# A change to a kernel

A Trainium2 kernel in raw Bass. Each change is traced through the code before it is run; then its result is given, and at the end why.

## The inputs

The reference program's inputs, by name, type and shape:

~~~text
x: float32 [6250, 256]
src: int32 [100000]
dst: int32 [100000]
edge_attr_8: float32 [100000, 8]
edge_type_8: int32 [100000]
L0_gnn_Wq: float32 [256, 256]
L0_gnn_Wk: float32 [256, 256]
L0_gnn_Wv: float32 [256, 256]
L0_gnn_Wo: float32 [256, 256]
L0_ffn_W1: float32 [256, 1024]
L0_ffn_b1: float32 [1024]
L0_ffn_Wg: float32 [1024, 8]
L0_ffn_bg: float32 [8]
L0_ffn_Wd: float32 [8, 1024, 256]
L0_ffn_bd: float32 [8, 256]
L1_gnn_W: float32 [8, 256, 256]
L1_gnn_attn_src: float32 [8, 32]
L1_gnn_attn_dst: float32 [8, 32]
L1_ffn_router_w: float32 [8, 256]
L1_ffn_w1: float32 [8, 256, 256]
L1_ffn_b1: float32 [8, 256]
L1_ffn_w2: float32 [8, 256, 256]
L1_ffn_b2: float32 [8, 256]
~~~

## The kernel

This version passes the check below. Parts that the changes do not touch are left out, as marked.

~~~python
from contextlib import ExitStack
import concourse.bass as bass
from concourse import mybir
ALU = mybir.AluOpType
ACT = mybir.ActivationFunctionType
AX = mybir.AxisListType
F32 = mybir.dt.float32
BF16 = mybir.dt.bfloat16
I32 = mybir.dt.int32
U32 = mybir.dt.uint32
P = 128
N, FEAT, HEADS = 6250, 256, 8
DH = FEAT // HEADS
E = 100000
RELS = 8
# ... lines 16 to 23 left out
IT = 16
# ... lines 25 to 39 left out
NUMC = FEAT + HEADS
# ... lines 41 to 90 left out
def shared(nc, ctx, m):
# ... lines 92 to 101 left out
    m.block_of = sb("block_of", [1, SPAD], I32)
# ... lines 103 to 107 left out
def has(t, count):
    return not isinstance(t, int) or 0 <= t < count
def need(eng, sem, value):
    if not isinstance(value, int) or value > 0:
        eng.wait_ge(sem, value)
# ... lines 113 to 124 left out
def attention_layer(nc, m, d):
    FLOOR = -1e38
    G = ITS
# ... lines 128 to 133 left out
    SUMS = 2
    ROW = 2 * FEAT + HEADS
    assert BANKS == RING and PAIRS % BANKS == 2
    with ExitStack() as ctx:
        s = sems(nc, m, "attn", "staged far masks turned turned_sb q_rows product reduced st_turned biased scan rows row_sums rows_l "
                 "cols most neg exp w_turned w_copied rows_f fac_in fac_out fac_less factor rescaled rescale weighted moved sums added "
# ... lines 140 to 162 left out
        TP = [ctx.enter_context(nc.psum_tensor(f"attn_TP{i}", [P, 1024], BF16)) for i in range(2)]
        QP = [ctx.enter_context(nc.psum_tensor(f"attn_QP{i}", [P, 2 * FEAT], F32)) for i in range(BANKS)]
        CH = ctx.enter_context(nc.psum_tensor("attn_CH", [P, 512], F32))
        SP = [ctx.enter_context(nc.psum_tensor(f"attn_SP{i}", [P, 512], F32)) for i in range(SUMS)]
        T, W = CH[:, 0:P], CH[:, P:2 * P]
        row_f, row_l = CH[0:1, 2 * P:3 * P], CH[0:1, 3 * P:4 * P]
        col_f, col_l, pfac = CH[:, P:P + 1], CH[:, P + 1:P + 2], CH[:, 2 * P:2 * P + HEADS]
        query = lambda blk: m.node[:, bass.ds(blk * NUMC + NUMC, FEAT)]
        def blocks_of(g, engine):
            return nc.values_load_multi_w_load_instructions(m.block_of[0:1, bass.ds(g * IT, IT)], engines=[engine], min_val=0,
                                                            max_val=LAST_BLOCK, skip_runtime_bounds_check_because="each is a step's "
                                                            "block number")[1]
        with nc.Block() as block:
# ... lines 176 to 206 left out
            def _(act):
# ... lines 208 to 231 left out
                def body(k, i, turn):
# ... lines 233 to 248 left out
                    if has(g, G):
# ... lines 250 to 254 left out
                        act.copy(KV[:, j * IT:(j + 1) * IT, 2 * FEAT:ROW], W.rearrange("p (h s) -> p s h", s=IT)).then_inc(s["w_copied"], 1)
# ... lines 256 to 272 left out
            def _(pe):
# ... lines 274 to 280 left out
                def dst_rows(k, i, blks, v):
                    if has(k, G) and v < PAIRS:
                        pe.wait_ge(s["turned_sb"], k * QUADS + (v // 2 + 1))
                        need(pe, s["product"], k * PAIRS + (v + 1 - BANKS))
                        for u in (2 * v, 2 * v + 1):
                            mm = pe.matmul(QP[(2 * i + v) % BANKS][:, (u % 2) * FEAT:(u % 2 + 1) * FEAT], OHT[:, u, :], query(blks[u]),
                                           start=True, stop=True)
                        mm.then_inc(s["q_rows"], 1)
                def sum_pair(c, j, v):
                    if has(c, G):
                        pe.wait_ge(s["weighted"], c * PAIRS + (v + 1))
                        if v % 2 == 0:
                            pe.wait_ge(s["moved"], c * QUADS + (v // 2 + 1))
                        for u in (2 * v, 2 * v + 1):
                            need(pe, s["added"], c * IT + (u + 1 - SUMS))
                            pe.matmul(SP[u % SUMS][:, 0:NUMC], KV[:, j * IT + u, 0:P], KV[:, j * IT + u, FEAT:ROW],
                                      start=True, stop=True).then_inc(s["sums"], 1)
                def body(k, i, turn):
                    g, j = k - 1, (i + 2) % 3
                    c, n = k - 2, (i + 1) % 3
                    to = blocks_of(k, mybir.EngineType.PE) if has(k, G) else None
                    dst_rows(k, i, to, 0)
                    if has(g, G):
                        pe.wait_ge(s["reduced"], (g + 1) * PAIRS)
                        need(pe, s["rescaled"], g)
                        pe.transpose(T, ST[:, :], m.ident[:, :]).then_inc(s["st_turned"], 1)
                    dst_rows(k, i, to, 1)
                    sum_pair(c, n, 0)
                    turn_masks(k, 2)
                    dst_rows(k, i, to, 2)
                    sum_pair(c, n, 1)
                    dst_rows(k, i, to, 3)
                    sum_pair(c, n, 2)
# ... lines 314 to 318 left out
                    dst_rows(k, i, to, 4)
                    sum_pair(c, n, 3)
                    dst_rows(k, i, to, 5)
                    sum_pair(c, n, 4)
# ... lines 323 to 327 left out
                    dst_rows(k, i, to, 6)
                    sum_pair(c, n, 5)
                    dst_rows(k, i, to, 7)
                    sum_pair(c, n, 6)
                    if has(g, G):
                        pe.wait_ge(s["rows_f"], 3 * g + 3)
                        pe.wait_ge(s["exp"], g + 1)
                        pe.transpose(W, EX[:, :], m.ident[:, :]).then_inc(s["w_turned"], 1)
                    turn_masks(k + 1, 1)
                    sum_pair(c, n, 7)
                    if has(g, G):
                        pe.wait_ge(s["fac_less"], g + 1)
                        pe.wait_ge(s["w_copied"], g + 1)
# ... lines 341 to 345 left out
            def _(dve):
# ... lines 347 to 368 left out
                def rescale(c, blks):
                    if has(c, G):
                        dve.wait_ge(s["rescaled"], c + 1)
                        need(dve, s["added"], c * IT)
                        acc = m.node[:, bass.ds(blks[0] * NUMC, FEAT)].rearrange("p (h c) -> p h c", c=DH)
                        dve.scalar_tensor_tensor(acc, FAC[:, :].unsqueeze(2).to_broadcast([P, HEADS, DH]), 1.0, acc, ALU.add, ALU.mult
                                                 ).then_inc(s["rescale"], 1)
                        den = m.node[:, bass.ds(blks[0] * NUMC + FEAT, HEADS)]
                        dve.scalar_tensor_tensor(den, FAC[:, :], 1.0, den, ALU.add, ALU.mult).then_inc(s["rescale"], 1)
                def add(c, blks, u):
                    if has(c, G):
# ... lines 380 to 384 left out
                        acc = m.node[:, bass.ds(blks[u] * NUMC, NUMC)]
                        dve.scalar_tensor_tensor(acc, acc, m.same[:, bass.ds(c * IT + u, 1)], SP[u % SUMS][:, 0:NUMC],
                                                 ALU.mult, ALU.add).then_inc(s["added"], 1)
                def add_bias(g, j, turn):
                    if has(g, G):
                        dve.wait_ge(runs_in[j], landed(turn, j != 2) * (16 * 5))
                        dve.wait_ge(s["st_turned"], g + 1)
                        dve.tensor_tensor(TB[:, :], T, bias[:, j, :], ALU.add).then_inc(s["biased"], 1)
# ... lines 393 to 438 left out
                def body(k, i, turn):
                    g, j = k - 1, (i + 2) % 3
                    c, n = k - 2, (i + 1) % 3
                    blks = blocks_of(c, mybir.EngineType.DVE) if has(c, G) else None
                    for v in range(PAIRS):
                        product(k, i, turn, v)
                        if v == 0:
                            add_bias(g, j, turn)
                            rescale(c, blks)
# ... lines 448 to 455 left out
                        add(c, blks, 2 * v)
# ... lines 457 to 460 left out
                        if v == 7 and has(g, G):
                            dve.wait_ge(s["w_copied"], g + 1)
                            weigh(g, j, 0)
                        sum_heads(k, i, v)
                        add(c, blks, 2 * v + 1)
# ... lines 466 to 481 left out
def pipeline(eng, body, lead, lag, count):
    turns = (count - lead - 4) // 2
# ... lines 484 to 488 left out
    for t in range(4 + 2 * turns, count + lag):
# ... lines 490 to 495 left out
def norm_front(nc, m, ctx, name, tiles, banks=2, rows=2):
# ... lines 497 to 505 left out
    T = [ctx.enter_context(nc.psum_tensor(f"{name}_T{i}", [P, 512], F32)) for i in range(banks)]
    f.T = [T[i * (banks - 1)][:, (2 - banks) * i * FEAT:(2 - banks) * i * FEAT + FEAT] for i in range(2)]
# ... lines 508 to 523 left out
def front_turn(pe, m, f, t, i):
    if has(t, f.tiles):
        pe.wait_ge(f.s["normed"], t + 1)
        need(pe, f.s["yT"], t + 1 - f.banks)
        for k in range(2):
            mm = pe.transpose(f.T[i][:, k * P:(k + 1) * P], f.Y[:, f.row(t, i), k * P:(k + 1) * P], m.ident[:, :])
        mm.then_inc(f.s["turned"], 1)
def front_copy(eng, copy, f, t, i, used, per=1):
    if has(t, f.tiles):
        eng.wait_ge(f.s["turned"], t + 1)
        need(eng, used, (t - 1) * per)
        copy(f.YT[:, i, :], f.T[i][:, 0:FEAT]).then_inc(f.s["yT"], 1)
def project_with_tables(nc, m, d):
    with ExitStack() as ctx:
        s = sems(nc, m, "qkv", "w mm q_out kv_out kv_free stored0 stored1")
        p = sems(nc, m, "prep", "last iota link ends ends_sb less bsel rows jt_turned jt jf jb dst src typ attr sent cleared "
                 "steps ids block_of rawf turned turned_sb ne tail scaled pl links mixed masked local out")
# ... lines 541 to 544 left out
        W = sb("W", [P, 2, 3 * FEAT], F32)
        X = sb("X", [P, 2, FEAT], F32)
        KV = sb("KV", [P, 2, 2 * FEAT], F32)
        Q = [ctx.enter_context(nc.psum_tensor(f"qkv_Q{i}", [P, 512], F32)) for i in range(2)]
        KVP = [ctx.enter_context(nc.psum_tensor(f"qkv_KV{i}", [P, 512], F32)) for i in range(2)]
# ... lines 550 to 581 left out
        pt = ctx.enter_context(nc.psum_tensor("prep_pt", [P, 2, 512], F32))
# ... lines 583 to 586 left out
        with nc.Block() as block:
            @block.sync
            def _(sp):
                def tables(t):
                    if t == -5:
                        for k in range(2):
                            sp.dma_start(W[:, k, :], d["wqkv"][k * P:(k + 1) * P, :]).then_inc(s["w"], 16)
# ... lines 594 to 597 left out
                    if t == 9:
                        sp.wait_ge(p["jf"], 32)
                        sp.dma_start(m.block_of[0:1, :], d["ji"].rearrange("k p -> (k p)")[0:SPAD].rearrange("(o s) -> o s", o=1)
                                     ).then_inc(p["block_of"], 16)
# ... lines 602 to 622 left out
                    if t == 17:
                        sp.wait_ge(p["local"], 1)
                        sp.dma_start(d["dst_rows"][0:FULL * P, :].rearrange("(k p) n -> p k n", p=P), local[:, 0:FULL, :]).then_inc(p["out"], 16)
                        sp.dma_start(d["dst_rows"][FULL * P:SPAD, :], local[0:left, FULL, :]).then_inc(p["out"], 16)
# ... lines 627 to 658 left out
                sp.wait_ge(p["block_of"], 16)
# ... lines 660 to 831 left out
            def _(pe):
# ... lines 833 to 869 left out
                def body(t, i):
                    if has(t, BLOCKS):
# ... lines 872 to 874 left out
                        for k in range(2):
                            pe.matmul(Q[i][:, 0:FEAT], f.YT[:, i, k * P:(k + 1) * P], W[:, k, 0:FEAT],
                                      start=(k == 0), stop=(k == 1))
                        for k in range(2):
                            mm = pe.matmul(KVP[i][:, :], f.YT[:, i, k * P:(k + 1) * P], W[:, k, FEAT:],
# ... lines 880 to 893 left out
def attend_and_route(nc, m, d):
    KC = HID // P
    with ExitStack() as ctx:
# ... lines 897 to 910 left out
        before = sb("before", [P, P], F32)
        ones = sb("ones", [P, P], F32)
        numbers = sb("numbers", [P, EXPERTS], F32)
        first = sb("first", [P, EXPERTS], F32)
# ... lines 915 to 921 left out
        after = m.sd[:, 2 * HID:2 * HID + BLOCKS * EXPERTS]
        drop = m.sd[:, 2 * HID + BLOCKS * EXPERTS:2 * HID + 2 * BLOCKS * EXPERTS]
# ... lines 924 to 938 left out
        HT = m.sd[:, 0:2 * HID].rearrange("p (i c) -> p i c", c=HID)
# ... lines 940 to 943 left out
        TO = ctx.enter_context(nc.psum_tensor("gate_TO", [P, 512], F32))
        OUT = ctx.enter_context(nc.psum_tensor("gate_OUT", [P, 512], F32))
        LG = ctx.enter_context(nc.psum_tensor("gate_LG", [P, 512], F32))
        CNT = ctx.enter_context(nc.psum_tensor("gate_CNT", [P, 512], F32))
        within, total = CNT[:, 0:BOTH], CNT[:, BOTH:2 * BOTH]
        HB = [ctx.enter_context(nc.psum_tensor(f"gate_HB{i}", [P, 512], F32)) for i in range(2)]
# ... lines 950 to 955 left out
        with nc.Block() as block:
# ... lines 957 to 1069 left out
            def _(dve):
# ... lines 1071 to 1122 left out
                def tables():
# ... lines 1124 to 1127 left out
                    link(dve.tensor_tensor(tiles[:, :], filled[:, 0:EXPERTS], first[:, :], ALU.subtract))
# ... lines 1129 to 1152 left out
                    link(dve.tensor_tensor(grid(after), spot_of[:, :].unsqueeze(2).to_broadcast([P, BLOCKS, EXPERTS - 1]),
                                           per_expert(first[:, 1:EXPERTS]), ALU.is_ge))
# ... lines 1155 to 1161 left out
                dve.tensor_scalar(first[:, :], m.iota_f[:, 0:EXPERTS], float(REGION), None, ALU.mult).then_inc(s["edges"], 1)
# ... lines 1163 to 1228 left out
def expert_of_sorted(nc, m, d):
    KC = HID // P
    with ExitStack() as ctx:
# ... lines 1232 to 1241 left out
        T = [ctx.enter_context(nc.psum_tensor(f"exp_T{i}", [P, 512], F32)) for i in range(2)]
        HB = [ctx.enter_context(nc.psum_tensor(f"exp_HB{i}", [P, 512], F32)) for i in range(2)]
        RB = [ctx.enter_context(nc.psum_tensor(f"exp_RB{i}", [P, 512], F32)) for i in range(2)]
        LEAD = 4
        with nc.Block() as block:
            @block.sync
            def _(sp):
                def base_of(n):
                    return sp.value_load(m.tile_base[0:1, bass.ds(n, 1)], min_val=0, max_val=SPARE + (EXPERTS - 1) * P)
# ... lines 1251 to 1281 left out
            def _(pe):
                def body(t, i):
# ... lines 1284 to 1286 left out
                    if has(t - 1, SORTED):
                        e = pe.value_load(m.tile_expert[0:1, bass.ds(t - 1, 1)], min_val=0, max_val=EXPERTS - 1)
# ... lines 1289 to 1295 left out
                    if has(n, SORTED):
                        slot_wait(pe, y_in[i], n, 16)
                        need(pe, s["yT"], n - 1)
                        for k in range(2):
                            mm = pe.transpose(T[i][:, k * P:(k + 1) * P], Y[:, i, k * P:(k + 1) * P], m.ident[:, :])
# ... lines 1301 to 1303 left out
            def _(dve):
                def body(t, i):
# ... lines 1306 to 1308 left out
                    if has(t - 1, SORTED):
                        e = dve.value_load(m.tile_expert[0:1, bass.ds(t - 1, 1)], min_val=0, max_val=EXPERTS - 1)
# ... lines 1311 to 1314 left out
                    if has(n, SORTED):
                        dve.wait_ge(s["turned"], n + 1)
                        need(dve, s["hidden"], (n - 1) * 2)
                        dve.tensor_copy(YT[:, i, :], T[i][:, 0:FEAT]).then_inc(s["yT"], 1)
                pipeline(dve, body, LEAD, 2, SORTED)
def project_relations(nc, m, d):
    RH = RELS * HEADS
    with ExitStack() as ctx:
# ... lines 1323 to 1337 left out
        HP = [ctx.enter_context(nc.psum_tensor(f"pr_H{i}", [P, 512], F32)) for i in range(4)]
        SP_ = [ctx.enter_context(nc.psum_tensor(f"pr_S{i}", [P, 512], F32)) for i in range(2)]
# ... lines 1340 to 1343 left out
        with nc.Block() as block:
# ... lines 1345 to 1393 left out
            def _(dve):
                def copy_fold():
                    dve.wait_ge(s["fold"], 2)
                    for h in range(2):
                        for j in range(2):
                            at = RELS * FEAT + j * RH
                            dve.tensor_copy(m.WX[:, h, at:at + RH].rearrange("p (r h) -> p r h", h=HEADS),
                                            SP_[h][:, 0:2 * RH].rearrange("p (r h) -> p r h", h=2 * HEADS)[
                                                :, :, j * HEADS:(j + 1) * HEADS]).then_inc(s["folded"], 1)
                dve.wait_ge(s["a"], 16)
                for k in range(2):
                    for j in range(2):
                        dve.tensor_scalar(AB[:, k, j * HEADS:(j + 1) * HEADS], m.hmask[:, k * HEADS:(k + 1) * HEADS],
                                          heads[:, 2 * j + k:2 * j + k + 1], None, ALU.mult).then_inc(s["heads"], 1)
                def body(t, i):
                    j = (i + 1) % 2
                    if isinstance(t, int) and t == -1:
                        copy_fold()
                    if has(t + 3, BLOCKS):
                        front_norm(dve, f, node(t + 3), t + 3, j)
                    if has(t + 4, BLOCKS):
                        dve.wait_ge(s["x2"], t + 5)
                        hold(dve, m)
                        front_stats(dve, m, f, node(t + 4), t + 4, i)
                    n = t + 5
                    if has(n, BLOCKS):
                        slot_wait(dve, r_in[j], n, 16)
                        dve.scalar_tensor_tensor(node(n), R[:, j, :], m.prob[:, bass.ds(n, 1)], node(n), ALU.mult,
                                                 ALU.add).then_inc(s["x2"], 1)
                    n = t + 7
                    if has(n, BLOCKS):
                        if has(n - 2, BLOCKS):
                            slot_wait(dve, r_in[j], n - 2, 16)
                        dve.tensor_copy(row_of[:, j:j + 1], m.row_in[:, bass.ds(n, 1)]).then_inc(s["staged"], 1)
                    if has(t, BLOCKS):
                        dve.wait_ge(s["sc_mm"], t + 1)
                        need(dve, s["rows_free"], t - 1)
                        dve.tensor_copy(by_rel(i)[:, :, FEAT:NUMC],
                                        SP_[i][:, 0:RH].rearrange("p (r h) -> p r h", h=HEADS)).then_inc(s["sc_out"], 1)
                        dve.tensor_copy(m.sd[:, bass.ds(t * RH, RH)].rearrange("p (h r) -> p h r", r=RELS),
                                        SP_[i][:, RH:2 * RH].rearrange("p (r h) -> p h r", h=HEADS)).then_inc(s["d_out"], 1)
                pipeline(dve, body, LEAD, 1, BLOCKS)
            @block.tensor
            def _(pe):
                def fold_heads():
                    pe.wait_ge(s["wn"], 32)
                    pe.wait_ge(s["heads"], 4)
                    for h in range(2):
                        for r in range(RELS):
                            for k in range(2):
                                mm = pe.matmul(fold(h, r), WN[:, k, r * FEAT + h * P:r * FEAT + (h + 1) * P], AB[:, k, :],
                                               start=(k == 0), stop=(k == 1))
                        mm.then_inc(s["fold"], 1)
                def body(t, i):
                    if isinstance(t, int) and t == -1:
                        fold_heads()
                    if isinstance(t, int) and t == 0:
                        pe.wait_ge(s["folded"], 4)
                    if has(t, BLOCKS):
                        pe.wait_ge(f.s["yT"], t + 1)
                        need(pe, s["sc_out"], t - 1)
                        need(pe, s["d_out"], t - 1)
                        for k in range(2):
                            mm = pe.matmul(SP_[i][:, 0:2 * RH], f.YT[:, i, k * P:(k + 1) * P], WX[:, k, RELS * FEAT:],
                                           start=(k == 0), stop=(k == 1))
                        mm.then_inc(s["sc_mm"], 1)
                        for g in range(4):
                            need(pe, s["h_out"], t * 4 + (g - 3))
                            for k in range(2):
                                mm = pe.matmul(HP[g][:, :], f.YT[:, i, k * P:(k + 1) * P], WX[:, k, g * 512:(g + 1) * 512],
                                               start=(k == 0), stop=(k == 1))
                            mm.then_inc(s["mm"], 1)
                    front_turn(pe, m, f, t + 2, i)
                pipeline(pe, body, LEAD, 1, BLOCKS)
def relational_layer(nc, m, d):
    RH = RELS * HEADS
    NEG_SLOPE = 0.2
    FLOOR = 0.0
    G = ITS
    PERIODS = G + 2
    RING = 3
    PAIRS = IT // 2
    QUADS = IT // 4
    SUMS = 5
    LEAD = 3
    with ExitStack() as ctx:
        s = sems(nc, m, "rel", "rel_of staged far masks near dst_masks q_rows q_used reduced scored sg_turned scan rows row_sums rows_l "
                 "cols most neg exp w_turned w_copied rows_f fac_in fac_out fac_less factor rescaled rescale weighted sums added cleared")
        v_in = [new_sem(nc, m, f"rel_v_in{i}") for i in range(RING)]
        runs_in = [new_sem(nc, m, f"rel_runs_in{i}") for i in range(RING)]
        rows_in = [new_sem(nc, m, f"rel_rows_in{i}") for i in range(2)]
        sb = lambda nm, sh, dt: ctx.enter_context(nc.sbuf_tensor(f"rel_{nm}", sh, dt))
        rel_of = sb("of", [P, SPAD * RELS], BF16)
        V = sb("V", [P, RING * IT, NUMC], F32)
        stage = sb("stage", [P, RING * IT], I32)
        OH = sb("OH", [P, RING * IT, P], F32)
        far = sb("far", [P, 4, P], F32)
        OHT = sb("OHT", [P, 2, IT, P], F32)
        prod = sb("prod", [P, 8 * RH], F32)
        ST = sb("ST", [P, IT * HEADS], F32)
        S1 = sb("S1", [P, IT * HEADS], F32)
        SG = sb("SG", [P, HEADS * IT], F32)
        A = sb("A", [P, P], F32)
        B = sb("B", [P, P], F32)
        EX = sb("EX", [P, P], F32)
        runs = sb("runs", [P, RING, 3 * P], F32)
        lw = sb("lw", [1, RING, HEADS * IT + 1], F32)
        lb = sb("lb", [1, RING, HEADS, IT], F32)
        carry = sb("carry", [1, HEADS, IT], F32)
        ahead = sb("ahead", [1, HEADS * IT], F32)
        back = sb("back", [1, HEADS * IT + 1], F32)
        fac = sb("fac", [1, 4, HEADS], F32)
        FAC = sb("FAC", [P, HEADS], F32)
        QP = [ctx.enter_context(nc.psum_tensor(f"rel_QP{i}", [P, 8 * RH], F32)) for i in range(2)]
        CH = ctx.enter_context(nc.psum_tensor("rel_CH", [P, 512], F32))
        SP = [ctx.enter_context(nc.psum_tensor(f"rel_SP{i}", [P, 512], F32)) for i in range(SUMS)]
        T, W = CH[:, 0:P], CH[:, P:2 * P]
# ... lines 1511 to 1518 stand in the diff
            @block.sync
            def _(sp):
                def body(k, i, turn):
                    if has(k, G):
                        need(sp, s["rows_f"], (k - RING + 1) * 3)
                        sp.dma_start(runs[:, i, :],
                                     d["runs"][bass.ds(k * IT, IT), :].unsqueeze(0).to_broadcast([HEADS, IT, 3 * P])).then_inc(runs_in[i], 16)
                        line = lambda j: d["links"][j * SGROUPS:(j + 1) * SGROUPS, :].rearrange("k p -> (k p)")[
                            bass.ds(k * IT, IT)].rearrange("(o s) -> o s", o=1)
                        every_head = lambda row: row[:, 0:IT - 1].unsqueeze(1).to_broadcast([1, HEADS, IT - 1])
                        sp.dma_start(lw[0:1, i, 0:HEADS * IT].rearrange("o (h s) -> o h s", s=IT)[:, :, 1:IT], every_head(line(0))
                                     ).then_inc(runs_in[i], 16)
                        sp.dma_start(lw[0:1, i, HEADS * IT:HEADS * IT + 1], line(0)[:, IT - 1:IT]).then_inc(runs_in[i], 16)
                        sp.dma_start(lb[0:1, i, :, 0:IT - 1], every_head(line(1))).then_inc(runs_in[i], 16)
                    dst_rows_in(k + 1)
                def dst_rows_in(k):
                    if has(k, G):
                        need(sp, s["q_rows"], (k - 1) * QUADS)
                        sp.dma_start(OHT[:, k % 2, :, :].rearrange("p a b -> p (a b)"),
                                     d["dst_rows"][k * IT:(k + 1) * IT, :].rearrange("s e -> (s e)").rearrange("(o n) -> o n", o=1)
                                     .to_broadcast([P, IT * P])).then_inc(rows_in[k % 2], 16)
                dst_rows_in(0)
                sp.dma_start(rel_of[:, :], d["relmask"][:, :]).then_inc(s["rel_of"], 16)
                sp.wait_ge(s["cleared"], 1)
                every_period(sp, body, PERIODS)
            @block.gpsimd
            def _(pool):
                def body(k, i, turn):
                    if has(k, G):
                        pool.wait_ge(s["staged"], k + 1)
                        for u in range(IT):
                            if u % 2 == 0:
                                need(pool, s["sums"], (k - RING) * IT + (u + 2))
                            pool.indirect_dma_start(out=V[:, i * IT + u, :], out_offset=None, in_=d["h_tab"][:, :],
                                                    in_offset=bass.IndirectOffsetOnAxis(ap=stage[:, i * IT + u:i * IT + u + 1], axis=0)
                                                    ).then_inc(v_in[i], 16)
                every_period(pool, body, PERIODS)
            @block.scalar
            def _(act):
                def restage(k, i):
                    if has(k, G):
                        act.copy(stage[:, i * IT:(i + 1) * IT], m.idx_rel[:, bass.ds(k * IT, IT)]).then_inc(s["staged"], 1)
                def near(k, q):
                    if has(k, G):
                        act.wait_ge(rows_in[k % 2], (k // 2 + 1) * 16)
                        act.activation(OHT[:, k % 2, 4 * q:4 * q + 4, :], OHT[:, k % 2, 4 * q:4 * q + 4, :], ACT.Abs, scale=-1.0,
                                       bias=m.row_no[:, 0:1]).then_inc(s["near"], 1)
                def dst_masks(k, q):
                    if has(k, G):
                        act.wait_ge(s["near"], k * QUADS + (q + 1))
                        act.activation(OHT[:, k % 2, 4 * q:4 * q + 4, :], OHT[:, k % 2, 4 * q:4 * q + 4, :], ACT.Relu, scale=-1.0,
                                       bias=1.0).then_inc(s["dst_masks"], 1)
                def distances(k, q):
                    if has(k, G):
                        need(act, s["masks"], k * QUADS + q)
                        for n in range(4):
                            act.activation(far[:, n, :], m.iota_f[:, :], ACT.Abs, scale=-1.0,
                                           bias=m.dst_in[:, bass.ds(k * IT + 4 * q + n, 1)]).then_inc(s["far"], 1)
                def masks(k, i, q):
                    if has(k, G):
                        need(act, s["sums"], (k - RING) * IT + (4 * q + 4))
                        act.wait_ge(s["far"], k * IT + (4 * q + 4))
                        at = i * IT + 4 * q
                        act.activation(OH[:, at:at + 4, :], far[:, :, :], ACT.Relu, scale=-1.0, bias=1.0).then_inc(s["masks"], 1)
                def body(k, i, turn):
                    g, j = k - 1, (i + 2) % 3
                    distances(k, 2)
                    near(k, 2)
                    masks(k, i, 2)
                    if has(g, G):
                        act.wait_ge(v_in[j], landed(turn, j != 2) * (16 * IT))
                    restage(k + 2, j)
                    dst_masks(k, 2)
                    distances(k, 3)
                    near(k, 3)
                    masks(k, i, 3)
                    dst_masks(k, 3)
                    distances(k + 1, 0)
                    near(k + 1, 0)
                    masks(k + 1, (i + 1) % 3, 0)
                    dst_masks(k + 1, 0)
                    if has(g, G):
                        act.wait_ge(s["neg"], g + 1)
                        act.activation(EX[:, :], B[:, :], ACT.Exp, scale=-1.0).then_inc(s["exp"], 1)
                        act.wait_ge(s["fac_in"], g + 1)
                        act.activation(fac[0:1, 2, :], fac[0:1, 1, :], ACT.Exp, scale=-1.0).then_inc(s["fac_out"], 1)
                        act.wait_ge(s["w_turned"], g + 1)
                        act.copy(V[:, j * IT:(j + 1) * IT, FEAT:NUMC], W.rearrange("p (h s) -> p s h", s=IT)).then_inc(s["w_copied"], 1)
                    distances(k + 1, 1)
                    near(k + 1, 1)
                    if has(g, G):
                        act.wait_ge(s["factor"], g + 1)
                        act.copy(FAC[:, :], pfac).then_inc(s["rescaled"], 1)
                    masks(k + 1, (i + 1) % 3, 1)
                    dst_masks(k + 1, 1)
                for n in range(2):
                    restage(n, n)
                for q in range(2):
                    distances(0, q)
                    near(0, q)
                    masks(0, 0, q)
                    dst_masks(0, q)
# ... lines 1621 to 1634 stand in the diff
                        if v % 2 == 0:
                            pe.wait_ge(s["masks"], c * QUADS + (v // 2 + 1))
                        pe.wait_ge(s["weighted"], c * PAIRS + (v + 1))
                        for u in (2 * v, 2 * v + 1):
                            need(pe, s["added"], c * IT + (u + 1 - SUMS))
                            pe.matmul(SP[(c * IT + u) % SUMS][:, 0:NUMC], OH[:, j * IT + u, :], V[:, j * IT + u, :],
                                      start=True, stop=True).then_inc(s["sums"], 1)
                def body(k, i, turn):
                    g, j = k - 1, (i + 2) % 3
                    c, n = k - 2, (i + 1) % 3
                    sum_pair(c, n, 0)
                    if has(g, G):
                        pe.wait_ge(s["scored"], g + 1)
# ... lines 1648 to 1679 stand in the diff
            @block.vector
            def _(dve):
                def dst_products(k, h):
                    if has(k, G):
                        dve.wait_ge(s["q_rows"], k * QUADS + (2 * h + 2))
                        need(dve, s["reduced"], k * 2 + h)
                        rel = rel_of[:, bass.ds(k * (IT * RELS) + h * RH, RH)].rearrange("p (a r) -> p a r", r=RELS)
                        dve.tensor_tensor(prod[:, :].rearrange("p (a h r) -> p a h r", h=HEADS, r=RELS),
                                          QP[h][:, :].rearrange("p (a h r) -> p a h r", h=HEADS, r=RELS),
                                          rel.unsqueeze(2).to_broadcast([P, 8, HEADS, RELS]), ALU.mult).then_inc(s["q_used"], 1)
                def dst_scores(k, h):
                    if has(k, G):
                        dve.wait_ge(s["q_used"], k * 2 + (h + 1))
                        dve.tensor_reduce(ST[:, h * RH:(h + 1) * RH], prod[:, :].rearrange("p (c r) -> p c r", r=RELS),
                                          AX.X, ALU.add).then_inc(s["reduced"], 1)
                def add(c, j, packed, u):
                    if has(c, G):
                        dve.wait_ge(s["sums"], c * IT + (u + 1))
                        need(dve, s["added"], c * IT + u)
                        acc = m.node[:, bass.ds(packed[u] * NUMC, NUMC)]
                        dve.tensor_tensor(acc, acc, SP[(c * IT + u) % SUMS][:, 0:NUMC], ALU.add).then_inc(s["added"], 1)
                def weigh(c, j, v):
                    if has(c, G) and v < PAIRS:
                        at = j * IT + 2 * v
                        rows = V[:, at:at + 2, 0:FEAT].rearrange("p s (a b) -> p s a b", b=DH)
                        dve.tensor_tensor(rows, rows, V[:, at:at + 2, FEAT:NUMC].unsqueeze(3).to_broadcast([P, 2, HEADS, DH]),
                                          ALU.mult).then_inc(s["weighted"], 1)
                def rescale(c, packed):
                    if has(c, G):
                        dve.wait_ge(s["rescaled"], c + 1)
                        need(dve, s["added"], c * IT)
                        first = packed[0] * NUMC
                        acc = m.node[:, bass.ds(first, FEAT)].rearrange("p (h c) -> p h c", c=DH)
                        dve.scalar_tensor_tensor(acc, FAC[:, :].unsqueeze(2).to_broadcast([P, HEADS, DH]), 1.0, acc, ALU.add, ALU.mult
                                                 ).then_inc(s["rescale"], 1)
                        den = m.node[:, bass.ds(first + FEAT, HEADS)]
                        dve.scalar_tensor_tensor(den, FAC[:, :], 1.0, den, ALU.add, ALU.mult).then_inc(s["rescale"], 1)
                def score(g, j, turn):
                    if has(g, G):
                        dve.wait_ge(v_in[j], landed(turn, j != 2) * (16 * IT))
                        dve.wait_ge(s["reduced"], 2 * g + 2)
                        dve.tensor_tensor(steps_heads(S1[:, :]), steps_heads(ST[:, :]), V[:, j * IT:(j + 1) * IT, FEAT:NUMC],
                                          ALU.add).then_inc(s["rows_l"], 1)
                        dve.wait_ge(s["rows_l"], 2 * g + 1)
                        dve.scalar_tensor_tensor(SG[:, :].rearrange("p (h s) -> p s h", s=IT), steps_heads(S1[:, :]),
                                                 NEG_SLOPE, steps_heads(S1[:, :]), ALU.mult, ALU.max).then_inc(s["scored"], 1)
                def scan_rows(g, j, turn):
                    if has(g, G):
                        dve.wait_ge(runs_in[j], landed(turn, j != 2) * (16 * 4))
                        dve.wait_ge(s["sg_turned"], g + 1)
                        dve.tensor_tensor_scan(A[:, :], runs[:, j, 0:P], T, -BIG, ALU.add, ALU.max).then_inc(s["scan"], 1)
                        dve.wait_ge(s["scan"], 2 * g + 1)
                        dve.tensor_tensor_scan(A[:, ::-1], runs[:, j, P:0:-1], A[:, ::-1], -BIG, ALU.add, ALU.max).then_inc(s["scan"], 1)
                def chain_rows(g, j):
                    if has(g, G):
                        dve.wait_ge(s["rows"], g + 1)
                        dve.tensor_copy(carry[0:1, :, 1:IT], row_l.rearrange("p (h s) -> p h s", s=IT)[:, :, 0:IT - 1]).then_inc(s["rows_l"], 1)
                        dve.tensor_tensor_scan(back[0:1, HEADS * IT - 1::-1], lb[0:1, j, :, :].rearrange("p h s -> p (h s)")[:, ::-1],
                                               row_f[:, ::-1], -BIG, ALU.add, ALU.max).then_inc(s["row_sums"], 1)
                        dve.wait_ge(s["rows_l"], 2 * g + 2)
                        dve.tensor_tensor_scan(ahead[0:1, :], lw[0:1, j, 0:HEADS * IT],
                                               carry[0:1, :, :].rearrange("p h s -> p (h s)"), -BIG, ALU.add, ALU.max).then_inc(s["row_sums"], 1)
                def maxima(g, j):
                    if has(g, G):
                        dve.wait_ge(s["cols"], g + 1)
                        dve.scalar_tensor_tensor(B[:, :], runs[:, j, P:2 * P], col_f, A[:, :], ALU.add, ALU.max).then_inc(s["most"], 1)
                        old = carry[0:1, :, 0]
                        dve.wait_ge(s["row_sums"], 2 * g + 2)
                        need(dve, s["rows_f"], 3 * g)
                        dve.scalar_tensor_tensor(fac[0:1, 0, :], back[0:1, 0:HEADS * IT:IT], runs[0:1, j, 0:1], old,
                                                 ALU.add, ALU.max).then_inc(s["rows_f"], 1)
                        dve.wait_ge(s["most"], 2 * g + 1)
                        dve.scalar_tensor_tensor(B[:, :], runs[:, j, 2 * P:3 * P], col_l, B[:, :], ALU.add, ALU.max).then_inc(s["most"], 1)
                        dve.tensor_scalar(fac[0:1, 1, :], old, FLOOR, None, ALU.max).then_inc(s["rows_f"], 1)
                        dve.wait_ge(s["most"], 2 * g + 2)
                        dve.scalar_tensor_tensor(B[:, :], B[:, :], FLOOR, T, ALU.max, ALU.subtract).then_inc(s["neg"], 1)
                        dve.wait_ge(s["rows_f"], 3 * g + 2)
                        dve.scalar_tensor_tensor(fac[0:1, 1, :], fac[0:1, 0, :], FLOOR, fac[0:1, 1, :], ALU.max, ALU.subtract).then_inc(s["fac_in"], 1)
                        dve.scalar_tensor_tensor(old, ahead[0:1, IT - 1::IT], lw[0:1, j, HEADS * IT:HEADS * IT + 1],
                                                 row_l[:, IT - 1::IT], ALU.add, ALU.max).then_inc(s["rows_f"], 1)
# ... lines 1760 to 1770 left out
                def body(k, i, turn):
# ... lines 1772 to 1774 left out
                    packed = blocks_of(c, mybir.EngineType.DVE) if has(c, G) else None
                    rescale(c, packed)
                    for v in range(PAIRS):
                        if v == 4:
                            maxima(g, j)
                        if v == PAIRS - 1 and has(g, G):
                            dve.wait_ge(s["w_copied"], g + 1)
# ... lines 1782 to 1784 left out
                        add(c, n, packed, 2 * v)
# ... lines 1786 to 1795 left out
                        add(c, n, packed, 2 * v + 1)
# ... lines 1797 to 1804 left out
def feed_forward_top2(nc, m, d):
    PAIRS = EXPERTS // 2
    CH = 2 * EXPERTS
    ROUTE, MIX, SUMS = 16, EXPERTS + 1, 3
    with ExitStack() as ctx:
# ... lines 1810 to 1815 left out
        b1 = sb("b1", [P, CH], F32)
# ... lines 1817 to 1819 left out
        HT = sb("HT", [P, CH, P], F32)
# ... lines 1821 to 1830 left out
        SMALL = ctx.enter_context(nc.psum_tensor("moe_SMALL", [P, 512], F32))
        bias_out, logits, c_turned = SMALL[:, 0:FEAT], SMALL[:, FEAT:FEAT + EXPERTS], SMALL[0:EXPERTS, 384:384 + P]
        HB = [ctx.enter_context(nc.psum_tensor(f"moe_HB{i}", [P, 512], F32)) for i in range(2)]
        YE = [ctx.enter_context(nc.psum_tensor(f"moe_YE{i}", [P, 512], F32)) for i in range(PAIRS)]
        node = lambda t, a=0, b=FEAT: m.node[:, bass.ds(t * NUMC + a, b - a)]
        LEAD = 7
        with nc.Block() as block:
# ... lines 1838 to 1873 left out
            def _(act):
                act.wait_ge(s["w1"], 48)
                def body(t, i):
                    if has(t, BLOCKS):
                        for c in range(CH):
# ... lines 1879 to 1886 left out
            def _(pe):
                def hidden(t, i, g):
                    if has(t, BLOCKS):
                        if g == 0:
                            pe.wait_ge(f.s["yT"], t + 1)
                        need(pe, s["gelu"], t * CH + (4 * g - 4))
# ... lines 1893 to 1897 left out
                def expert_pair(t, g):
                    if has(t, BLOCKS):
                        pe.wait_ge(s["gelu"], t * CH + (4 * g + 4))
# ... lines 1901 to 1939 left out
            def _(dve):
# ... lines 1941 to 1967 left out
                def body(t, i):
# ... lines 1969 to 1989 left out
                    if has(n, BLOCKS):
                        link = LoopLink(dve, s["summed"], n, SUMS)
# ... lines 1992 to 2005 left out
def program(nc, d):
    with ExitStack() as ctx:
# ... lines 2008 to 2016 left out
        with ExitStack() as routes:
# ... lines 2018 to 2024 left out
            m.sd = sb("sd", [P, BLOCKS * RELS * HEADS], F32)
# ... lines 2026 to 2043 left out
LAYOUT = {
    "wqkv": lambda g: stacked([g["L0_gnn_Wq"].T, g["L0_gnn_Wk"].T, g["L0_gnn_Wv"].T]),
    "wo": lambda g: g["L0_gnn_Wo"].T,
    "w1": lambda g: g["L0_ffn_W1"],
    "b1": lambda g: g["L0_ffn_b1"].reshape(HID // P, P).T,
# ... lines 2049 to 2054 left out
    "att": lambda g: stacked([g["L1_gnn_attn_src"].reshape(2, P).T, g["L1_gnn_attn_dst"].reshape(2, P).T]),
    "router": lambda g: g["L1_ffn_router_w"].T,
    "m1": lambda g: g["L1_ffn_w1"].transpose(1, 0, 2).reshape(FEAT, EXPERTS * FEAT),
    "mb1": lambda g: g["L1_ffn_b1"].reshape(EXPERTS * 2, P).T,
# ... lines 2059 to 2064 left out
SCRATCH = {
# ... lines 2066 to 2077 left out
    "dst_rows": ((SPAD, P), F32),
# ... lines 2079 to 2109 left out
~~~

## The check

Each version is built for the chip and then run in the instruction-level simulator with its race detector on. The run must end, and the outputs must be finite and agree with the reference within bounds. A version can fail by a data race, a semaphore race, a deadlock, NaN or inf, wrong values, a read of memory that it has not written, or a refusal by the build. The simulator fills memory that was never written with NaN and refuses most reads of bytes that still belong to an earlier tile.

## Change 1, to the kernel above

~~~diff
--- before.py
+++ after.py
@@ -1511,8 +1511,8 @@
         row_f, row_l = CH[0:1, 2 * P:3 * P], CH[0:1, 3 * P:4 * P]
         col_f, col_l, pfac = CH[:, P:P + 1], CH[:, P + 1:P + 2], CH[:, 2 * P:2 * P + HEADS]
         steps_heads = lambda a: a.rearrange("p (s h) -> p s h", h=HEADS)
-        def blocks_of(g, engine):
-            return nc.values_load_multi_w_load_instructions(m.block_of[0:1, bass.ds(g * IT, IT)], engines=[engine], min_val=0,
+        def blocks_of(g, engine, first=0, count=IT):
+            return nc.values_load_multi_w_load_instructions(m.block_of[0:1, bass.ds(g * IT + first, count)], engines=[engine], min_val=0,
                                                             max_val=LAST_BLOCK, skip_runtime_bounds_check_because="each is a step's "
                                                             "block number")[1]
         with nc.Block() as block:
@@ -1621,14 +1621,15 @@
                 every_period(act, body, PERIODS)
             @block.tensor
             def _(pe):
-                def dst_rows(k, packed, q):
+                def dst_rows(k, q):
                     if has(k, G):
+                        blks = blocks_of(k, mybir.EngineType.PE, 4 * q, 4)
                         pe.wait_ge(s["dst_masks"], k * QUADS + (q + 1))
                         if q % 2 == 0:
                             need(pe, s["q_used"], (k - 1) * 2 + (q // 2 + 1))
                         for u in range(4 * q, 4 * q + 4):
                             mm = pe.matmul(QP[q // 2][:, (u % 8) * RH:(u % 8 + 1) * RH], OHT[:, k % 2, u, :],
-                                           m.sd[:, bass.ds(packed[u] * RH, RH)], start=True, stop=True)
+                                           m.sd[:, bass.ds(blks[u - 4 * q] * RH, RH)], start=True, stop=True)
                         mm.then_inc(s["q_rows"], 1)
                 def sum_pair(c, j, v):
                     if has(c, G):
@@ -1648,32 +1649,31 @@
                         need(pe, s["rescaled"], g)
                         pe.transpose(T, SG[:, :], m.ident[:, :]).then_inc(s["sg_turned"], 1)
                     sum_pair(c, n, 1)
-                    packed = blocks_of(k, mybir.EngineType.PE) if has(k, G) else None
-                    dst_rows(k, packed, 0)
+                    dst_rows(k, 0)
                     sum_pair(c, n, 2)
                     if has(g, G):
                         pe.wait_ge(s["scan"], 2 * g + 2)
                         pe.transpose(row_f, A[:, 0:1], m.ident[:, :])
                         pe.transpose(row_l, A[:, P - 1:P], m.ident[:, :]).then_inc(s["rows"], 1)
-                    dst_rows(k, packed, 1)
+                    dst_rows(k, 1)
                     sum_pair(c, n, 3)
-                    dst_rows(k, packed, 2)
+                    dst_rows(k, 2)
                     sum_pair(c, n, 4)
                     if has(g, G):
                         pe.wait_ge(s["row_sums"], 2 * g + 2)
                         pe.transpose(col_f, ahead[0:1, :], m.ident[0:1, 0:1])
                         pe.transpose(col_l, back[0:1, 1:HEADS * IT + 1], m.ident[0:1, 0:1]).then_inc(s["cols"], 1)
-                    dst_rows(k, packed, 3)
+                    dst_rows(k, 3)
                     sum_pair(c, n, 5)
+                    sum_pair(c, n, 6)
                     if has(g, G):
                         pe.wait_ge(s["rows_f"], 3 * g + 3)
                         pe.wait_ge(s["exp"], g + 1)
+                        need(pe, s["w_copied"], g)
                         pe.transpose(W, EX[:, :], m.ident[:, :]).then_inc(s["w_turned"], 1)
-                    sum_pair(c, n, 6)
                     if has(g, G):
                         pe.wait_ge(s["fac_less"], g + 1)
                         pe.wait_ge(s["masks"], g * QUADS + 1)
-                        pe.wait_ge(s["w_copied"], g + 1)
                         pe.matmul(pfac, OH[0:1, j * IT, :], fac[0:1, 3, :], start=True, stop=True).then_inc(s["factor"], 1)
                     sum_pair(c, n, 7)
                 every_period(pe, body, PERIODS)
~~~

### Trace

1. The hunks, in the diff's order.
- Hunk 1: `blocks_of` gains `first=0, count=IT` and loads `m.block_of[0:1, g*IT + first : +count]`.
- Hunk 2: PE's `dst_rows(k, q)` loads its own four block numbers and indexes `blks[u - 4 * q]`. It touches QP, OHT and m.sd.
- Hunk 3: the `packed` load leaves the PE body and four calls lose an argument. `sum_pair(c, n, 6)` moves ahead of the W transpose. `need(pe, s["w_copied"], g)` is added before that transpose, and `pe.wait_ge(s["w_copied"], g + 1)` before the pfac matmul is removed. The bank concerned is CH.

2. Are the indices of the smaller loads right? For q=0, u runs 0..3, the load covers k*16+0..3, and blks[0..3] is used. For q=1, u=4..7 gives blks[0..3] from k*16+4. For q=3, u=12..15 and the load ends at k*16+15, the last entry of that step group. These are the values that `packed[u]` held. DVE still calls `blocks_of(c, ...)` with the defaults, so it gets 16 values. The load sits inside `if has(k, G)`, so nothing past the last group is read. At most four values are loaded at a time where there were 16.

3. Who writes `block_of` before these reads? The projection phase fills it by `sp.dma_start(m.block_of[0:1, :], ...)` and executes `sp.wait_ge(p["block_of"], 16)`. The bytes and the phase of reading are unchanged, so this closes.

4. Can moving `sum_pair(c, n, 6)` forward hang? It handles u=12,13. It waits for weighted c*8+7, masks c*4+4 at v=6, and added c*16+8 and c*16+9. The last of these is the add of u=8, made by DVE in its v=4 trip after `maxima(g, j)`. `maxima` needs cols g+1, and PE issues the column transposes before `dst_rows(k, 3)` and `sum_pair(c, n, 5)`, so they precede this point. DVE's wait on w_copied g+1 comes only at v=7, after add u=13 of v=6. Masks for c were made in earlier periods. The W transpose then needs rows_f 3g+3 and exp g+1, both fed from `maxima` at v=4. No printed line closes a cycle.

5. Does ACT depend on the moved sums? `masks(k+1, ..., 0)` needs sums (k-2)*16+4 = c*16+4, given by `sum_pair(c, n, 1)`, before the exp. `masks(k+1, ..., 1)` needs c*16+8, given by pair 3. Both are reached well before W.

6. The CH bank has 512 fp32 columns, 2 KiB, one bank. T is columns 0..127, W 128..255, row_f 256..383, row_l 384..511. col_f and col_l are 128 and 129, inside W. pfac is 256..263, inside row_f. PE writes every part, DVE reads T, rows and columns, and ACT reads W and pfac.

7. Is W overwritten before the previous copy? At g=0 `need` emits nothing and there was no earlier copy. At g=1 it waits for w_copied 1. The column transposes of g=1 also write columns 128 and 129, earlier than that wait. Before them, the T transpose executes `need(pe, s["rescaled"], g)`, that is rescaled 1. ACT increments that at `act.copy(FAC[:, :], pfac)`, which follows the W copy on its queue. The Trainium skill describes ScalarE's queue as strict FIFO. DVE has also waited on w_copied 1 at its v=7 trip of the previous period, before feeding row_sums 4. The next writes into W are held on both paths, so that side closes.

8. Does pfac overwrite row_f too early? PE waits rows_f 3g+3 before the W transpose, and that increment comes from the last `maxima` instruction, after the row_f scan. All printed DVE readers of this round's CH are before it. That closes.

9. What now separates ACT's read of W from the pfac matmul? ACT executes exp, then `fac_out`, then `act.wait_ge(s["w_turned"], g + 1)`, then `act.copy(V[...], W...)` incrementing w_copied. PE executes the W transpose (w_turned), then waits fac_less g+1 and masks g*4+1, then `pe.matmul(pfac, ...)`. For g=0, w_turned=1 releases ACT's copy. PE needs fac_less 1 and masks 1. masks 1 is from an early ACT instruction. fac_less follows from the factor chain, whose ACT part is `fac_out`, incremented before the copy of W starts. Neither printed wait reports the end of that copy.

10. Could fac_less carry the copy's completion through DVE? Its increment is in left-out DVE lines. It would do so only if DVE issued it after `dve.wait_ge(s["w_copied"], g + 1)` at v=7. By its inputs, fac_out and the fac entries, it needs nothing from W, and V's weights are separate data. The unchanged code held both waits side by side on PE. The printed lines give no order, though this hidden placement leaves some doubt.

11. Do the different columns help? W is 128..255 and pfac 256..263, so no byte overlaps. The copy reads all 128 partitions of the bank, and pfac writes 128 partitions of the same one. The Trainium skill's PSUM page says that a TensorE write and a ScalarE read in the same bank and quadrant at once are a collision, even at disjoint columns, with wrong data for the reader. The middle trips and the last (g=G-1) have the same pair of instructions. Previously w_copied g+1 separated them, and `sum_pair(c, n, 6)` also stood between in time. Both have gone.

12. After pfac, ACT's FAC copy waits `factor` g+1, and the next T transpose waits `rescaled`, so those neighbours stay ordered. QP reuse still has `q_used`, unchanged.

13. Weighing: the indexing and the slot order hold, and no cycle appears. The one fault found is the PE write of pfac against ACT's read of W in the CH bank, with no printed wait between them in any group. The forecast is a PSUM bank conflict reported as a data race. The remaining doubt is the hidden place of fac_less.

Verdict before the run: it fails with a data race (chance of passing: 14 in 100).

### Result

The version failed with a data race.

~~~text
PsumBankConflict: PSUM bank conflict (core 0): Activation READ(rel_CH) and the earlier PE WRITE(rel_CH) both use PSUM bank 2, partitions 0-31, and nothing orders them: the earlier instruction is PE instruction #6914 and engine Activation is only synchronized with PE instructions through #6913.
Prior Instruction I-52744 :  PE Matmult wait:S[rel_masks]>=1 out=[dt.float32@rel_CH_set+256:[[512, 128], [1, 8]]] in=[dt.float32@rel_fac_set+24:[[32, 1], [1, 8]], dt.float32@rel_OH_set:[[6144, 1], [1, 128]]] start_tensor_calc=True stop_tensor_calc=True tile_size=(32, 128) tile_position=(0, 0)  update:S[rel_factor]++1
Current Instruction I-49528 : ACT TensorCopy wait:S[rel_w_turned]>=1 out=[dt.float32@rel_V_set+256:[[12672, 128], [264, 16], [1, 8]]] in=[dt.float32@rel_CH_set+128:[[512, 128], [1, 16], [16, 8]]]  update:S[rel_w_copied]++1
~~~

## Trying a fix

Steps 9 and 11 found this: PE #6914 is the `pfac` matmul at rel_CH+256, and ACT's `rel_w_turned>=1` read at +128 is synchronized only through #6913. The removed `w_copied` wait supplied the order; it must stand before that matmul again.

~~~diff
--- before.py
+++ after.py
@@ -1675,4 +1675,5 @@
                         pe.wait_ge(s["fac_less"], g + 1)
                         pe.wait_ge(s["masks"], g * QUADS + 1)
+                        pe.wait_ge(s["w_copied"], g + 1)
                         pe.matmul(pfac, OH[0:1, j * IT, :], fac[0:1, 3, :], start=True, stop=True).then_inc(s["factor"], 1)
                     sum_pair(c, n, 7)
~~~

ACT's copy now ends before `pfac` is written, in every group. The copy needs only `w_turned` g+1, which PE has already issued, so the wait closes no cycle. The moved `sum_pair(c, n, 6)` first runs at c=0, after the point of failure; its need for added c*16+9 is met by DVE's v=4 trip, before DVE waits for `w_copied`. Left-out DVE lines before the weighing of pair 6 are the remaining risk. Chance of passing: 92 in 100.

The patched version passed the check.

The pass confirms that `act.copy` and the `pfac` matmul are now ordered in every group; the patched version was not run on a chip. The patch cures the fault. It gives up one part of the change, the overlap of that copy with the matmul, and leaves `need(pe, s["w_copied"], g)` redundant. The forecast's "needs only `w_turned` g+1" is false: ACT's queue also passes `act.wait_ge(s["fac_in"], g + 1)` first. No cycle follows, since DVE issues the `fac_in` increment before the `rows_f` increment to 3g+3 that PE awaits ahead of the W transpose. Its left-out DVE lines remain unread.

## Why change 1 failed

The deciding rule is the Trainium skill's, on its PSUM page: two engines may not use one bank and quadrant at once, whatever the columns. Before the change, `pe.wait_ge(s["w_copied"], g + 1)` kept `pfac` behind ACT's copy of W. The new `need(pe, s["w_copied"], g)` reports only the previous group's copy.

A chip can be harmed: when the accesses coincide, that page gives `PSUM_COLLISION` and mostly wrong data for the reader. No chip run is shown.

The trace in hindsight. The forecast was right, and steps 9 and 11 decided it. Step 10 rested on left-out DVE lines; the message settles that doubt, since `fac_less` did not carry the copy's completion. Step 4's absence of a deadlock rests on printed lines, as the `weigh` calls are left out; the patched version keeps the moved `sum_pair(c, n, 6)` and ends its run.

To carry over. When a wait is moved from g + 1 to g so that a buffer's reader may finish later, list every access by another engine, read or write, to that buffer's PSUM bank in the same quadrants, other columns included, and find what orders each against the reader.
